# A change to a kernel

A Trainium2 kernel in raw Bass. Each change is traced through the code before it is run; then its result is given, and at the end why.

## The inputs

From the reference program:

~~~python
kernel_name = 'mk_perceiver_d4_seqx_r4_d6ad29'
~~~

The reference program's inputs, by name, type and shape:

~~~text
x: float32 [1, 128, 512]
ctx_2048: float32 [1, 12544, 512]
mask_BxSx4224_bf0: bool [1, 128, 1056]
mask_BxS2_bk0: bool [1, 12544]
mask_1xSxS2_ff0: float32 [1, 128, 12544]
L0_xattn_wq: float32 [512, 512]
L0_xattn_wk: float32 [512, 512]
L0_xattn_wv: float32 [512, 512]
L0_xattn_wo: float32 [512, 512]
L0_attn_wq_idx: float32 [512, 2048]
L0_attn_wk_idx: float32 [512, 128]
L0_attn_w_iw: float32 [512, 16]
L0_attn_wq: float32 [512, 2048]
L0_attn_wk: float32 [512, 128]
L0_attn_wv: float32 [512, 128]
L0_attn_wo: float32 [2048, 512]
L0_ffn_Wr: float32 [16, 512]
L0_ffn_br: float32 [16]
L0_ffn_W1: float32 [2048, 512]
L0_ffn_W2: float32 [512, 2048]
L1_attn_W_in: float32 [512, 1536]
L1_attn_b_in: float32 [1536]
L1_attn_W_out: float32 [512, 512]
L1_attn_b_out: float32 [512]
L1_attn_gamma: float32 [512]
L1_attn_beta: float32 [512]
L1_ffn_base_W: float32 [512, 512]
L1_ffn_router_W: float32 [32, 512]
L1_ffn_A: float32 [64, 512]
L1_ffn_B: float32 [512, 64]
L1_ffn_biases: float32 [64]
L2_xattn_Wq: float32 [512, 2048]
L2_xattn_bq: float32 [2048]
L2_xattn_Wk: float32 [512, 512]
L2_xattn_bk: float32 [512]
L2_xattn_Wv: float32 [512, 512]
L2_xattn_bv: float32 [512]
L2_xattn_Wo: float32 [2048, 512]
L2_xattn_qn_w: float32 [128]
L2_xattn_kn_w: float32 [128]
L2_attn_wq: float32 [512, 512]
L2_attn_bq: float32 [512]
L2_attn_wk: float32 [512, 512]
L2_attn_bk: float32 [512]
L2_attn_wv: float32 [512, 512]
L2_attn_bv: float32 [512]
L2_attn_wo: float32 [512, 512]
L2_attn_bo: float32 [512]
L2_ffn_W1: float32 [2048, 512]
L2_ffn_W2: float32 [512, 2048]
L2_ffn_W3: float32 [2048, 512]
L3_xattn_Wq: float32 [512, 512]
L3_xattn_Wk: float32 [512, 512]
L3_xattn_Wv: float32 [512, 512]
L3_attn_Wq: float32 [512, 2048]
L3_attn_Wk: float32 [512, 2048]
L3_attn_Wv: float32 [512, 2048]
L3_attn_Wo: float32 [2048, 512]
L3_attn_betas: float32 [1, 16, 1, 128]
L3_ffn_w_router: float32 [512]
L3_ffn_wq: float32 [512, 2048]
L3_ffn_bq: float32 [2048]
L3_ffn_wk: float32 [512, 1024]
L3_ffn_bk: float32 [1024]
L3_ffn_wv: float32 [512, 1024]
L3_ffn_bv: float32 [1024]
L3_ffn_wo: float32 [2048, 512]
L3_ffn_w_gate: float32 [512, 2048]
L3_ffn_w_up: float32 [512, 2048]
L3_ffn_w_down: float32 [2048, 512]
L3_ffn_ln1_w: float32 [512]
L3_ffn_ln2_w: float32 [512]
~~~

## The kernel

This version passes the check below. Parts that the changes do not touch are left out, as marked.

~~~python
from contextlib import ExitStack, contextmanager
import concourse.bass as bass
import numpy as np
from concourse import mybir
F32 = mybir.dt.float32
F32R = mybir.dt.float32r
U8 = mybir.dt.uint8
ALU = mybir.AluOpType
ACT = mybir.ActivationFunctionType
X = mybir.AxisListType.X
P = 128
D = 512
DC = D // P
KV = 12544
# ... lines 15 to 17 left out
GROUPS = KV // GROUP
# ... lines 19 to 68 left out
class WeightRing:
    def __init__(self, core, dram, start=0):
        self.names = [name for name, n in UNITS for _ in range(n)][start:]
        self.total = len(self.names)
        self.dram = [dram[start + u].rearrange("p (c n) -> p c n", c=DC) for u in range(self.total)]
# ... lines 74 to 77 left out
    def load(self, sp, n):
        sp.dma_start(self.slots[:, n % RING], self.dram[n]).then_inc(self.landed[n % RING], 16)
# ... lines 80 to 85 left out
class Core:
    def __init__(self, nc, ctx, dram):
        self.nc, self.ctx, self.dram = nc, ctx, dram
        self.sems, self.serial = {}, 0
    def sbuf(self, name, shape, dt=F32):
        return self.ctx.enter_context(self.nc.sbuf_tensor(name, shape, dt))
# ... lines 92 to 105 left out
    def scratch(self, **shapes):
        with ExitStack() as stack:
            self.serial += 1
            yield [stack.enter_context(self.nc.sbuf_tensor(f"{k}_{self.serial}", v, F32)) for k, v in shapes.items()]
def norm_stage(core, src, dst, dstT, eps, rms=False, gain=None, shift=None, loads=(), scale=1.0):
    nc, ps, c = core.nc, core.psum, core
    with core.scratch(stats=[P, 6], moments=[P, 2], spread=[P, 1], rstd=[P, 1], square=[P, D]) as (
        stats, moments, spread, rstd, square,
    ), core.stage() as block:
        @block.sync
        def _(sp):
            for to, frm in loads:
                sp.dma_start(to, frm).then_inc(c.sem("operands_landed"), 16)
            if loads:
                sp.wait_ge(c.sem("operands_landed"), 16 * len(loads))
        @block.vector
        def _(dve):
            link = Chain(dve, c.sem("dve_chain"))
            if rms:
                link(nc.vector.tensor_tensor(square[:, :], src, src, ALU.mult))
                link(nc.vector.tensor_reduce(moments[:, 1:2], square[:, :], X, ALU.add))
# ... lines 127 to 139 left out
            if loads:
                dve.wait_ge(c.sem("operands_landed"), 16 * len(loads))
# ... lines 142 to 163 left out
def transpose_stage(core, rows, cols, n, scale=1.0):
    nc, ps, c = core.nc, core.psum, core
# ... lines 166 to 183 left out
def rows_stage(core, aT, units, evacuate, on_scalar=False, after=None):
    nc, ps, c = core.nc, core.psum, core
# ... lines 186 to 216 left out
def cols_stage(core, aT, units, outT, scale=1.0):
    nc, ps, c = core.nc, core.psum, core
# ... lines 219 to 240 left out
def down_stage(core, hT, units, evacuate, freed=()):
    nc, ps, c = core.nc, core.psum, core
# ... lines 243 to 260 left out
def heads_stage(core, q, k, v, mask, scale, out, value_rows=P):
    nc, ps, c = core.nc, core.psum, core
    G = HEADS // 4
    with core.scratch(scores0=[P, 4, P], scores1=[P, 4, P], probsT0=[P, 4, P], probsT1=[P, 4, P],
                      neg_max=[P, HEADS], total=[P, HEADS], inverse=[P, HEADS]) as (
        scores0, scores1, probsT0, probsT1, neg_max, total, inverse,
    ), core.stage() as block:
# ... lines 268 to 298 left out
        def _(dve):
            link = Chain(dve, c.sem("dve_chain"))
            def add_mask(g):
# ... lines 302 to 304 left out
                link(nc.vector.scalar_tensor_tensor(
                    out=scores[g % 2][:, :, :], in0=ps[g % 2][:, :].rearrange("p (j t) -> p j t", j=4), scalar=scale,
                    in1=mask.unsqueeze(1).to_broadcast([P, 4, P]), op0=ALU.mult, op1=ALU.add))
                nc.vector.tensor_reduce(neg_max[:, 4 * g:4 * g + 4], scores[g % 2][:, :, :], X, ALU.max,
# ... lines 309 to 344 left out
def wide_stage(core, qT, out, own_kT=None, own_v=None, seen=None):
    nc, ps, c = core.nc, core.psum, core
    pieces = ((0, 3), (3, 5), (5, PER))
    with core.scratch(rows0=[P, PER, D], rows1=[P, PER, D], row_parts=[P, 2, PER, D], col_parts=[P, 2, DC, GROUP],
                      q_parts=[P, 2, DC, P], probs=[P, 2, TILE], probT_parts=[P, 2, PER * P], seen_scores=[P, 2, TILE],
                      unseen=[P, 2, TILE], acc=[P, D], own_p=[P, P], own_pT=[P, P], top=[P, 1], neg0=[P, 1],
                      neg1=[P, 1], decay0=[P, 1], decay1=[P, 1], part0=[P, 1], part1=[P, 1], total=[P, 1]) as (
        rows0, rows1, row_parts, col_parts, q_parts, probs, probT_parts, seen_scores, unseen, acc, own_p, own_pT,
        top, neg0, neg1, decay0, decay1, part0, part1, total,
    ), core.stage() as block:
# ... lines 355 to 359 left out
        def seen_of(g):
            return seen[:, bass.ds(g * GROUP, GROUP)].rearrange("p (a n) -> p a n", a=2)
        @block.sync
        def _(sp):
            for b in range(2):
                for p, (k0, k1) in enumerate(pieces):
                    sp.dma_start(rows[b][:, k0:k1, :], core.dram["ctx_rows"][b, :, k0:k1, :]).then_inc(
                        c.sem(f"rows_landed_{b}_{p}"), 16)
            with sp.Fori(0, GROUPS // 2 - 1) as i:
                for b in range(2):
                    for p, (k0, k1) in enumerate(pieces):
                        sp.wait_ge(c.sem("row_lo_ready"), i * (2 * PER) + (b * PER + k1))
                        sp.dma_start(rows[b][:, k0:k1, :], core.dram["ctx_rows"][
# ... lines 373 to 434 left out
        def _(dve):
            link = Chain(dve, c.sem("dve_chain"))
            def maximum(b, g):
                dve.wait_ge(c.sem("scores_ready"), g + 1)
                if seen is None:
# ... lines 440 to 493 left out
            else:
                dve.wait_ge(c.sem("own_step"), 1)
                nc.vector.tensor_reduce(neg[1][:, :], ps[7][:, 0:P], X, ALU.max, negate=True).then_inc(
# ... lines 497 to 503 left out
            nc.vector.tensor_scalar(out, acc[:, :], top[:, 0:1], None, ALU.mult)
        @block.scalar
        def _(act):
            def column_hi(b, n, k):
                act.wait_ge(c.sem("columns_ready"), n * PER + (k + 1))
                nc.scalar.copy(short(col_parts[:, 0, :, k * P:(k + 1) * P]), columns_bank(b, k).rearrange(
                    "p (c t) -> p c t", c=DC)).then_inc(c.sem("col_hi_ready"), 1)
            def row_hi(b, g, k, weigh):
                if weigh:
                    act.wait_ge(c.sem("chunk_weighed"), (g - 1) * PER + (k + 1))
                nc.scalar.copy(short(row_parts[:, 0, k, :]), rows[b][:, k, :]).then_inc(c.sem("row_hi_ready"), 1)
            def exps(b, g):
                act.wait_ge(c.sem("max_ready"), g + 1)
                nc.scalar.activation(decay[b][:, :], neg[1 - b][:, :], ACT.Exp, scale=-1.0, bias=neg[b][:, 0:1])
                act.wait_ge(c.sem("probs_transposed"), g + 1)
                nc.scalar.activation(probs[:, :, :], scores if seen is None else probs[:, :, :], ACT.Exp,
                                     bias=neg[b][:, 0:1], accum_out=part[b][:, :]).then_inc(c.sem("probs_ready"), 1)
            def step(b, g, attend, prepare, weigh):
                if attend and seen is not None:
                    act.wait_ge(c.sem("topped"), g + 1)
                    nc.scalar.activation(unseen[:, :, :], seen_of(g), ACT.Copy, scale=1e30, bias=-1e30).then_inc(
                        c.sem("unseen_ready"), 1)
                for k in range(PER):
                    if prepare:
                        column_hi(1 - b, g + 1, k)
                    if attend and k == 4:
                        exps(b, g)
                    if attend and k % 2 == 1:
                        row_hi(b, g, k // 2, weigh)
                if attend:
                    act.wait_ge(c.sem("probs_transposed"), g + 2)
                    nc.scalar.copy(short(probT_parts[:, 0, :]), probsT).then_inc(c.sem("probT_hi_ready"), 1)
                    for k in range(PER // 2, PER):
                        row_hi(b, g, k, weigh)
            nc.scalar.copy(short(q_parts[:, 0, :, :]), qT[:, :, :]).then_inc(c.sem("q_hi_ready"), 1)
            if own_kT is not None:
                act.wait_ge(c.sem("own_max_ready"), 1)
                nc.scalar.activation(own_p[:, :], ps[7][:, 0:P], ACT.Exp, bias=neg[1][:, 0:1],
                                     accum_out=total[:, :]).then_inc(c.sem("own_probs_ready"), 1)
                act.wait_ge(c.sem("own_step"), 2)
                nc.scalar.copy(own_pT[:, :], ps[7][:, P:2 * P]).then_inc(c.sem("own_probsT_ready"), 1)
            over_steps(act, step)
def add_to_x(core):
    def evacuate(bank, link):
        link(core.nc.vector.tensor_tensor(core.x, core.x, bank, ALU.add))
    return evacuate
def l0_xattn(core):
    ring, nc = core.ring, core.nc
    with core.scratch(xn=[P, D], xnT=[P, DC, P], qT=[P, DC, P], kT=[P, DC, P], v=[P, D],
                      o=[P, D]) as (xn, xnT, qT, kT, v, o):
        norm_stage(core, core.x, xn[:, :], xnT[:, :, :], 1e-5)
        cols_stage(core, xnT, ring.take("L0_xattn_wq"), qT, scale=D ** -0.5)
        cols_stage(core, xnT, ring.take("L0_xattn_wk"), kT)
        rows_stage(core, xnT, ring.take("L0_xattn_wv"), lambda j, bank, link: nc.vector.tensor_copy(v[:, :], bank))
        wide_stage(core, qT, o[:, :], own_kT=kT, own_v=v[:, :])
        transpose_stage(core, o, qT, DC)
        down_stage(core, qT, ring.take("L0_xattn_wo"), add_to_x(core))
def small_products_stage(core, aT, products, evacuate, refills=()):
    nc, c = core.nc, core
    with core.stage() as block:
        @block.tensor
        def _(pe):
            for out, kind, w in products:
                for i in range(DC):
                    lhsT, rhs = (aT[:, i, :], w[:, i, :]) if kind == "rows" else (w[:, i, :], aT[:, i, :])
                    last = nc.tensor.matmul(out, lhsT, rhs, start=(i == 0), stop=(i == DC - 1))
            last.then_inc(c.sem("products_ready"), 1)
        @block.vector
        def _(dve):
            dve.wait_ge(c.sem("products_ready"), 1)
            evacuate(Chain(dve, c.sem("dve_chain")))
def chain_stage(core, steps):
    c = core
    with core.stage() as block:
        def run(engine, name):
            for n, (who, step) in enumerate(steps):
                if who == name:
                    if n:
                        engine.wait_ge(c.sem("step_done"), n)
                    step().then_inc(c.sem("step_done"), 1)
# ... lines 584 to 589 stand in the diff
    wk_idx, wk, wv, w_iw = small[:, :, 0:P], small[:, :, P:2 * P], small[:, :, 2 * P:3 * P], small[:, :, 3 * P:]
    hadamard = core.table["hadamard"]
    K = 64
    with core.scratch(xn=[P, D], xnT=[P, DC, P], qT=[P, HEADS, P], oT=[P, HEADS, P], keysT=[P, P], kT=[P, P],
                      v=[P, P], head_weight=[P, HEADS], index=[P, P], work=[P, P], top8=[P, 8], mask=[P, P]) as (
        xn, xnT, qT, oT, keysT, kT, v, head_weight, index, work, top8, mask,
    ):
        norm_stage(core, core.x, xn[:, :], xnT[:, :, :], 1e-5,
                   loads=[(core.operands[:, 0:DC * 400], core.dram["L0_attn_small"])])
        cols_stage(core, xnT, ring.take("L0_attn_wq_idx"), oT)
        def evacuate(link):
            nc.vector.tensor_copy(keysT[:, :], ps[0][:, 0:P])
            nc.vector.tensor_copy(kT[:, :], ps[1][:, 0:P])
            nc.vector.tensor_copy(v[:, :], ps[2][:, 0:P])
            link(nc.vector.tensor_copy(head_weight[:, :], ps[3][:, 0:HEADS]))
        small_products_stage(core, xnT, [(ps[0][:, 0:P], "cols", wk_idx), (ps[1][:, 0:P], "cols", wk),
                                         (ps[2][:, 0:P], "rows", wv), (ps[3][:, 0:HEADS], "rows", w_iw)], evacuate)
        with core.stage() as block:
            @block.tensor
            def _(pe):
                for g in range(4):
                    nc.tensor.matmul(ps[g][:, :], hadamard, oT[:, 4 * g:4 * g + 4, :].rearrange("p h t -> p (h t)"),
                                     start=True, stop=True).then_inc(c.sem("transform_ready"), 1)
                nc.tensor.matmul(ps[4][:, 0:P], hadamard, keysT[:, :], start=True, stop=True).then_inc(
                    c.sem("transform_ready"), 1)
            @block.scalar
            def _(act):
                for g in range(4):
                    act.wait_ge(c.sem("transform_ready"), g + 1)
                    nc.scalar.activation(qT[:, 4 * g:4 * g + 4, :].rearrange("p h t -> p (h t)"), ps[g][:, :],
                                         ACT.Copy, scale=P ** -0.5)
            @block.vector
            def _(dve):
                dve.wait_ge(c.sem("transform_ready"), 5)
                nc.vector.tensor_scalar(keysT[:, :], ps[4][:, 0:P], P ** -0.5, None, ALU.mult)
        with core.stage() as block:
            @block.tensor
            def _(pe):
                for h in range(HEADS):
                    last = nc.tensor.matmul(ps[h // 4][:, (h % 4) * P:(h % 4 + 1) * P], qT[:, h, :], keysT[:, :],
                                            start=True, stop=True)
                    if h % 4 == 3:
                        last.then_inc(c.sem("logits_ready"), 1)
            @block.scalar
            def _(act):
                for g in range(4):
                    act.wait_ge(c.sem("logits_ready"), g + 1)
                    nc.scalar.activation(oT[:, 4 * g:4 * g + 4, :].rearrange("p h t -> p (h t)"), ps[g][:, :],
                                         ACT.Relu).then_inc(c.sem("relu_ready"), 1)
            @block.vector
            def _(dve):
                link = Chain(dve, c.sem("dve_chain"))
                link(nc.vector.memset(index[:, :], 0.0))
                for h in range(HEADS):
                    dve.wait_ge(c.sem("relu_ready"), h // 4 + 1)
                    link(nc.vector.scalar_tensor_tensor(out=index[:, :], in0=oT[:, h, :],
                                                        scalar=head_weight[:, h:h + 1], in1=index[:, :],
                                                        op0=ALU.mult, op1=ALU.add))
                link(nc.vector.tensor_tensor(index[:, :], index[:, :], core.table["causal"], ALU.add))
                link(nc.vector.tensor_copy(work[:, :], index[:, :]))
                for _ in range(K // 8):
                    link(nc.vector.max(top8[:, :], work[:, :]))
                    link(nc.vector.match_replace(work[:, :], top8[:, :], work[:, :], TAKEN))
                link(nc.vector.tensor_scalar(index[:, :], index[:, :], NEG / 2, None, ALU.is_gt))
                link(nc.vector.scalar_tensor_tensor(out=mask[:, :], in0=work[:, :], scalar=TAKEN / 2,
                                                    in1=index[:, :], op0=ALU.is_le, op1=ALU.mult))
                link(nc.vector.tensor_scalar(mask[:, :], mask[:, :], 1.0, -NEG, ALU.subtract, ALU.mult))
        cols_stage(core, xnT, ring.take("L0_attn_wq"), qT)
        heads_stage(core, lambda h: qT[:, h, :], lambda h: kT[:, :], lambda h: v[:, :], mask[:, :], P ** -0.5,
                    lambda g, bank: nc.scalar.copy(oT[:, 4 * g:4 * g + 4, :].rearrange("p h t -> p (h t)"), bank[:, :]))
        down_stage(core, oT, ring.take("L0_attn_wo"), add_to_x(core))
def l0_ffn(core):
    ring, nc, ps = core.ring, core.nc, core.psum
    router = core.operands[:, 0:DC * 16].rearrange("p (c n) -> p c n", c=DC)
    bias = core.operands[:, DC * 16:DC * 16 + 16]
    E, PAD = 16, 8
    with core.scratch(xn=[P, D], xnT=[P, DC, P], h=[P, HEADS, P], hT=[P, HEADS, P], prob=[P, E + PAD],
                      left=[P, E + PAD], top8=[P, 8], neg_max=[P, 1], chosen=[P, E]) as (
        xn, xnT, h, hT, prob, left, top8, neg_max, chosen,
    ):
        norm_stage(core, core.x, xn[:, :], xnT[:, :, :], 1e-5,
                   loads=[(core.operands[:, 0:DC * 16], core.dram["L0_ffn_small"]),
                          (bias, core.dram["L0_ffn_rows"].partition_broadcast(P))])
        def evacuate(link):
            link(nc.vector.tensor_tensor(prob[:, 0:E], ps[0][:, 0:E], bias, ALU.add))
        small_products_stage(core, xnT, [(ps[0][:, 0:E], "rows", router)], evacuate)
        chain_stage(core, [
            ("vector", lambda: nc.vector.tensor_reduce(neg_max[:, :], prob[:, 0:E], X, ALU.max, negate=True)),
            ("scalar", lambda: nc.scalar.activation(prob[:, 0:E], prob[:, 0:E], ACT.Exp, bias=neg_max[:, 0:1])),
            ("vector", lambda: nc.vector.memset(prob[:, E:E + PAD], -1.0)),
            ("vector", lambda: nc.vector.max(top8[:, :], prob[:, :])),
            ("vector", lambda: nc.vector.memset(top8[:, 4:8], -1.0)),
            ("vector", lambda: nc.vector.match_replace(left[:, :], top8[:, :], prob[:, :], TAKEN)),
            ("vector", lambda: nc.vector.tensor_scalar(chosen[:, :], left[:, 0:E], TAKEN / 2, None, ALU.is_le)),
        ])
        rows_stage(core, xnT, ring.take("L0_ffn_W1"),
                   lambda j, bank, link: nc.scalar.activation(h[:, 4 * j:4 * j + 4, :].rearrange("p e t -> p (e t)"),
                                                              bank, ACT.Gelu),
                   on_scalar=True,
                   after=lambda link: link(nc.vector.tensor_tensor(
                       h[:, :, :], h[:, :, :], chosen[:, :].unsqueeze(2).to_broadcast([P, E, P]), ALU.mult)))
        transpose_stage(core, h[:, :, :].rearrange("p e t -> p (e t)"), hT, HEADS)
# ... lines 692 to 707 stand in the diff
    V = nc.vector.tensor_tensor
    return [
        ("vector", lambda: V(t[0], first, cos, ALU.mult)),
        ("vector", lambda: V(t[1], second, sin, ALU.mult)),
        ("vector", lambda: V(t[2], second, cos, ALU.mult)),
        ("vector", lambda: V(t[3], first, sin, ALU.mult)),
        ("vector", lambda: V(first, t[0], t[1], ALU.subtract)),
        ("vector", lambda: V(second, t[2], t[3], ALU.add)),
    ]
def head_norm_steps(core, rows, heads, width, eps, square, sums, mean=True):
    nc = core.nc
    r3 = rows.rearrange("p (h d) -> p h d", h=heads)
    s3 = square.rearrange("p (h d) -> p h d", h=heads)
    return [
        ("vector", lambda: nc.vector.tensor_tensor(square, rows, rows, ALU.mult)),
        ("vector", lambda: nc.vector.tensor_reduce(sums, s3, X, ALU.add)),
        ("vector", lambda: nc.vector.tensor_scalar(sums, sums, 1.0 / width if mean else 1.0, eps, ALU.mult, ALU.add)),
        ("gpsimd", lambda: nc.gpsimd.tensor_tensor(sums, sums, core.minus_half[:, 0:heads], ALU.pow)),
        ("vector", lambda: nc.vector.tensor_tensor(r3, r3, sums.unsqueeze(2).to_broadcast([P, heads, width]),
                                                   ALU.mult)),
    ]
def l1_attn(core):
    ring, nc, ps, c = core.ring, core.nc, core.psum, core
    ops = core.operands
    b_in, b_out, gamma, beta = ops[:, 0:3 * D], ops[:, 3 * D:4 * D], ops[:, 4 * D:5 * D], ops[:, 5 * D:6 * D]
    R = D // 2
    cos, sin = core.table["cos1"], core.table["sin1"]
    with core.scratch(xn=[P, D], xnT=[P, DC, P], xg=[P, D], xgT=[P, DC, P], qkv=[P, 3 * D], square=[P, D],
                      turn=[P, 4, R // 2], sums=[P, 1], y=[P, D]) as (xn, xnT, xg, xgT, qkv, square, turn, sums, y):
        norm_stage(core, core.x, xn[:, :], xnT[:, :, :], 1e-5,
                   loads=[(ops[:, 0:6 * D], core.dram["L1_attn_rows"].partition_broadcast(P))])
        norm_stage(core, xn[:, :], xg[:, :], xgT[:, :, :], 1e-5, gain=gamma, shift=beta)
        rows_stage(core, xgT, ring.take("L1_attn_W_in"),
                   lambda j, bank, link: nc.vector.tensor_tensor(qkv[:, j * D:(j + 1) * D], bank,
                                                                 b_in[:, j * D:(j + 1) * D], ALU.add))
        steps = []
        for part in (1, 2):
            rows = qkv[:, part * D:(part + 1) * D]
            pairs = rows[:, 0:R].rearrange("p (i two) -> p i two", two=2)
            steps += rotation_steps(core, pairs[:, :, 0], pairs[:, :, 1], cos, sin, [turn[:, i, :] for i in range(4)])
            steps += head_norm_steps(core, rows, 1, D, 0.0, square[:, :], sums[:, :], mean=False)
        steps.append(("vector", lambda: nc.vector.tensor_tensor(y[:, :], qkv[:, D:2 * D], qkv[:, 2 * D:3 * D], ALU.mult)))
        chain_stage(core, steps)
        with core.stage() as block:
            @block.tensor
            def _(pe):
                nc.tensor.matmul(ps[0][:, :], core.ones, y[:, :], start=True, stop=True).then_inc(
                    c.sem("token_sum_ready"), 1)
            @block.vector
            def _(dve):
                link = Chain(dve, c.sem("dve_chain"))
                dve.wait_ge(c.sem("token_sum_ready"), 1)
                link(nc.vector.tensor_scalar(square[:, :], ps[0][:, :], 0.5, 0.5, ALU.mult, ALU.add))
                link(nc.vector.tensor_tensor(y[:, :], square[:, :], qkv[:, 0:D], ALU.mult))
                link(nc.vector.tensor_tensor(core.x, core.x, xn[:, :], ALU.add))
                link(nc.vector.tensor_tensor(core.x, core.x, b_out, ALU.add))
        transpose_stage(core, y, xgT, DC)
        down_stage(core, xgT, ring.take("L1_attn_W_out"), add_to_x(core))
def l1_ffn(core):
    ring, nc, ps, c = core.ring, core.nc, core.psum, core
    R, K = 64, 8
    ops = core.operands
    small = ops[:, 0:DC * 96].rearrange("p (c n) -> p c n", c=DC)
    upT, biases = ops[0:R, 384:384 + D], ops[:, 896:896 + R]
    with core.scratch(xn=[P, D], xnT=[P, DC, P], sig=[P, R // 2], logits=[P, R], mid=[P, R], top8=[P, 8], left=[P, R],
                      total=[P, 1], midT=[R, P]) as (xn, xnT, sig, logits, mid, top8, left, total, midT):
        norm_stage(core, core.x, xn[:, :], xnT[:, :, :], 1e-5,
                   loads=[(ops[:, 0:384], core.dram["L1_ffn_small"]), (upT, core.dram["L1_ffn_BT"]),
                          (biases, core.dram["L1_ffn_rows"].partition_broadcast(P))])
        def evacuate(link):
            nc.vector.tensor_copy(sig[:, :], ps[0][:, 0:R // 2])
            link(nc.vector.tensor_copy(mid[:, :], ps[0][:, R // 2:R // 2 + R]))
        small_products_stage(core, xnT, [(ps[0][:, 0:96], "rows", small)], evacuate)
        l3, b3 = logits[:, :].rearrange("p (r two) -> p r two", two=2), biases.rearrange("p (r two) -> p r two", two=2)
        V = nc.vector
        chain_stage(core, [
            ("scalar", lambda: nc.scalar.activation(sig[:, :], sig[:, :], ACT.Sigmoid)),
            ("vector", lambda: V.tensor_tensor(l3, sig[:, :].unsqueeze(2).to_broadcast([P, R // 2, 2]), b3, ALU.add)),
            ("vector", lambda: V.max(top8[:, :], logits[:, :])),
            ("vector", lambda: V.match_replace(left[:, :], top8[:, :], logits[:, :], TAKEN)),
            ("vector", lambda: V.tensor_reduce(total[:, :], top8[:, :], X, ALU.add)),
# ... lines 789 to 822 left out
        self.before = {h: ("values" if h % 2 else "keys", h // 2) for h in range(2 * PER)}
        self.after = {2 * j + 2: ("keysT", j) for j in range(PER)}
# ... lines 825 to 837 left out
def grouped_stage(core, qT, wk, wv, bk, acc, total):
    nc, c, ps = core.nc, core, core.psum
    side = SideBank()
    with core.scratch(ctx0=[P, DC, P], ctx1=[P, DC, P], parts0=[P, 2, DC, P], parts1=[P, 2, DC, P],
                      w=[P, 2, 2, DC, D], keysT0=[P, KVH, GROUP], keysT1=[P, KVH, GROUP],
                      values0=[P, PER, D], values1=[P, PER, D], mask0=[P, 2, TILE], mask1=[P, 2, TILE],
                      probs0=[P, 2, TILE], probs1=[P, 2, TILE], probsT0=[P, PER, P], probsT1=[P, PER, P],
                      keys0=[P, D], keys1=[P, D], square=[P, D], sumsq=[P, KVH], rnorm=[P, KVH],
                      top=[P, HEADS], neg0=[P, HEADS], neg1=[P, HEADS], decay0=[P, HEADS], decay1=[P, HEADS],
# ... lines 847 to 849 left out
    ), core.stage() as block:
        ctxT, keysT, values, mask = [ctx0, ctx1], [keysT0, keysT1], [values0, values1], [mask0, mask1]
        probs, probsT, keys, neg = [probs0, probs1], [probsT0, probsT1], [keys0, keys1], [neg0, neg1]
        decay, part, parts = [decay0, decay1], [part0, part1], [parts0, parts1]
        dram, units = core.dram, (wk, wv)
        @block.sync
        def _(sp):
            def load_mask(b, g, masked):
                sp.wait_ge(c.sem("scores_masked"), masked * HEADS + 2)
                sp.dma_start(mask[b][:, :, :].rearrange("p a n -> p (a n)"),
                             dram["score_mask"][bass.ds(g, 1)].rearrange("a p n -> (a p) n")).then_inc(
                    c.sem(f"mask_landed_{b}"), 16)
            def two_groups(i, chunks):
                for m in range(chunks):
                    sp.wait_ge(c.sem("ctx_lo_ready"), i * (2 * PER) + (m + 1))
                    sp.dma_start(ctxT[m % 2][:, :, :], dram["ctxT_chunks"][bass.ds(
# ... lines 866 to 871 left out
            for b in range(2):
                sp.dma_start(ctxT[b][:, :, :], dram["ctxT_chunks"][b]).then_inc(c.sem(f"ctxT_landed_{b}"), 16)
# ... lines 874 to 945 left out
        def _(dve):
# ... lines 947 to 953 left out
            def spread_of_keys(g, j):
                dve.wait_ge(c.sem("keys_squared"), g * PER + (j + 1))
                nc.vector.tensor_reduce(sumsq[:, :], square[:, :].rearrange("p (h d) -> p h d", h=KVH), X,
# ... lines 957 to 969 left out
            def mask_scores(b, h, g):
# ... lines 971 to 973 left out
                nc.vector.tensor_tensor_reduce(
                    out=probs[h % 2][:, :, :], in0=core.banks[:, 2 * (h % 2):2 * (h % 2) + 2, 0:TILE],
                    in1=mask[b][:, :, :], scale=1.0, scalar=-3e38, op0=ALU.add, op1=ALU.max,
# ... lines 977 to 1081 left out
def l2_xattn(core):
# ... lines 1083 to 1086 left out
    rows = core.dram["L2_xattn_rows"]
    V = nc.vector
    with core.scratch(qT=[P, HEADS, P], acc=[P, HEADS, P], total=[P, HEADS]) as (qT, acc, total):
        with core.scratch(xn=[P, D], xnT=[P, DC, P], q=[P, HEADS * P], square=[P, HEADS * P], sums=[P, HEADS],
                          bias=[P, HEADS * P]) as (xn, xnT, q, square, sums, bias):
            norm_stage(core, core.x, xn[:, :], xnT[:, :, :], 1e-5,
                       loads=[(ops, rows[0:2 * D + 2 * P].partition_broadcast(P)),
                              (bias[:, :], rows[2 * D + 2 * P:2 * D + 2 * P + HEADS * P].partition_broadcast(P))])
# ... lines 1095 to 1116 left out
def l2_attn(core):
# ... lines 1118 to 1120 left out
    V = nc.vector
    with core.scratch(xn=[P, D], xnT=[P, DC, P], q=[P, D], k=[P, D], v=[P, D], qT=[P, DC, P], kT=[P, DC, P],
                      own_qT=[P, HEADS, P], oT=[P, DC, P]) as (xn, xnT, q, k, v, qT, kT, own_qT, oT):
        norm_stage(core, core.x, xn[:, :], xnT[:, :, :], 1e-5,
                   loads=[(ops, core.dram["L2_attn_rows"].partition_broadcast(P))])
# ... lines 1126 to 1140 left out
def l2_ffn(core):
    ring, nc, ps, c = core.ring, core.nc, core.psum, core
    F = 2048
    V = nc.vector
    with core.scratch(xn=[P, D], xnT=[P, DC, P], h=[P, F], other=[P, F], hT=[P, HEADS, P], outT=[P, HEADS, P]) as (
        xn, xnT, h, other, hT, outT,
    ):
# ... lines 1148 to 1177 left out
def narrow_stage(core, own_qT, wkeys, wvalues):
    nc, c, ps = core.nc, core, core.psum
    chunks = KV // P
    with core.scratch(ctx0=[P, DC, P], ctx1=[P, DC, P], parts0=[P, 2, DC, P], parts1=[P, 2, DC, P],
                      keysT0=[P, 8, P], keysT1=[P, 8, P], values0=[P, NARROW, 32], values1=[P, NARROW, 32],
                      probs0=[P, 4, D], probs1=[P, 4, D], keys=[P, D], key_parts=[P, HEADS, 2, 32], square=[P, D],
                      sumsq=[P, NARROW], rnorm=[P, NARROW], w=[P, 2, 2, DC, D]) as (
        ctx0, ctx1, parts0, parts1, keysT0, keysT1, values0, values1, probs0, probs1, keys, key_parts, square,
        sumsq, rnorm, w,
    ), core.stage() as block:
# ... lines 1188 to 1193 left out
        def _(sp):
            chunk_of = core.dram["ctxT_chunks"]
# ... lines 1196 to 1273 left out
        def _(dve):
# ... lines 1275 to 1278 left out
            def chunk(b, g, attend, prepare):
# ... lines 1280 to 1283 left out
                nc.vector.tensor_reduce(sumsq[:, :], square[:, :].rearrange("p (h d) -> p h d", h=NARROW), X,
# ... lines 1285 to 1363 left out
def l3_xattn(core):
    ring, nc, ps, c = core.ring, core.nc, core.psum, core
    V = nc.vector
    with core.scratch(own_qT=[P, 8, 2, 2, P], outT=[P, 8, P], out=[P, D], inverse=[P, 8, 4]) as (
        own_qT, outT, out, inverse,
    ):
        with core.scratch(xn=[P, D], xnT=[P, DC, P], q=[P, D], square=[P, D], sums=[P, NARROW], twice=[P, 2 * D],
                          qT=[P, 8, P], own=[P, 2, 8, P]) as (xn, xnT, q, square, sums, twice, qT, own):
# ... lines 1372 to 1416 left out
def l3_attn(core):
    ring, nc, ps, c = core.ring, core.nc, core.psum, core
    V = nc.vector
    F = HEADS * P
    rest = core.operands[:, 0:HEADS]
    with core.scratch(xn=[P, D], xnT=[P, DC, P], qT=[P, HEADS, P], kT=[P, HEADS, P], v=[P, F],
                      oT=[P, HEADS, P]) as (xn, xnT, qT, kT, v, oT):
        norm_stage(core, core.x, xn[:, :], xnT[:, :, :], 1e-5, loads=[(rest, core.dram["L3_attn_betas"])])
# ... lines 1425 to 1441 left out
def l3_ffn(core):
    ring, nc, ps, c = core.ring, core.nc, core.psum, core
    V = nc.vector
# ... lines 1445 to 1449 left out
    with core.scratch(xn=[P, D], xnT=[P, DC, P], score=[P, 1], score_all=[P, P], row=[P, P], left=[P, P], top8=[P, 8],
                      chosen=[P, 1], gate=[P, 1], mask=[P, P], x1=[P, D], h2=[P, D], h2T=[P, DC, P]) as (
        xn, xnT, score, score_all, row, left, top8, chosen, gate, mask, x1, h2, h2T,
    ):
        norm_stage(core, core.x, xn[:, :], xnT[:, :, :], 1e-5,
                   loads=[(ops, core.dram["L3_ffn_rows"].partition_broadcast(P))])
        chain_stage(core, [
            ("vector", lambda: V.tensor_tensor(x1[:, :], xn[:, :], router, ALU.mult)),
            ("vector", lambda: V.tensor_reduce(score[:, :], x1[:, :], X, ALU.add)),
# ... lines 1459 to 1461 left out
        with core.stage() as block:
# ... lines 1463 to 1466 left out
            def _(dve):
# ... lines 1468 to 1474 left out
                link(V.tensor_scalar(mask[:, :], row[:, :], 1.0, -NEG, ALU.subtract, ALU.mult))
                link(V.tensor_tensor(mask[:, :], mask[:, :], core.table["causal"], ALU.min))
                link(V.tensor_tensor(row[:, :], row[:, :], core.ident, ALU.mult))
                link(V.tensor_reduce(chosen[:, :], row[:, :], X, ALU.add))
                link(V.tensor_tensor(gate[:, :], gate[:, :], chosen[:, :], ALU.mult))
        with core.scratch(h=[P, D], hT=[P, DC, P], q=[P, F], k=[P, KV_HEADS * P], v=[P, KV_HEADS * P],
                          qT=[P, HEADS, P], kT=[P, KV_HEADS, P], turn=[P, 2 * F], oT=[P, HEADS, P]) as (
            h, hT, q, k, v, qT, kT, turn, oT,
        ):
# ... lines 1484 to 1499 left out
            heads_stage(core, lambda i: qT[:, i, :], lambda i: kT[:, i // 2, :],
                        lambda i: v[:, (i // 2) * P:(i // 2 + 1) * P], mask[:, :], P ** -0.5,
# ... lines 1502 to 1505 left out
        with core.scratch(up=[P, F], upT=[P, HEADS, P]) as (up, upT):
# ... lines 1507 to 1521 left out
def build(nc, dram, first=0, last=12):
    with ExitStack() as ctx:
        core = Core(nc, ctx, dram)
        core.banks = ctx.enter_context(nc.psum_tensor("banks", [P, 8, D], F32))
        core.psum = [core.banks[:, i, :] for i in range(8)]
# ... lines 1527 to 1530 left out
        core.ring = WeightRing(core, dram["weights"], names.index(s))
        x = core.sbuf("x", [P, D])
        zeros = core.sbuf("zeros", [P, D])
        ones = core.sbuf("ones", [P, P])
        half = core.sbuf("minus_half", [P, 32])
        tables = core.sbuf("tables", [P, TABLES])
        core.x, core.zeros, core.ones, core.minus_half = x[:, :], zeros, ones[:, :], half
        core.table = {name: tables[:, a:b] for name, (a, b) in TABLE_AT.items()}
        core.ident = core.table["identity"]
        with core.stage() as block:
            @block.sync
            def _(sp):
                sp.dma_start(x[:, :], dram["x"]).then_inc(core.sem("x_landed"), 16)
                sp.dma_start(tables[:, :], dram["tables"]).then_inc(core.sem("x_landed"), 16)
# ... lines 1545 to 1548 left out
            def _(dve):
                nc.vector.memset(zeros[:, :], 0.0)
                nc.vector.memset(ones[:, :], 1.0)
# ... lines 1552 to 1556 left out
        with core.stage() as block:
            @block.sync
            def _(sp):
                sp.dma_start(dram["out"], x[:, :]).then_inc(core.sem("out_stored"), 16)
# ... lines 1561 to 1606 left out
def layout(a):
# ... lines 1608 to 1618 left out
    return {
# ... lines 1620 to 1622 left out
        "ctxT_chunks": np.ascontiguousarray(ctx.reshape(KV // P, P, DC, P).transpose(0, 3, 2, 1)),
# ... lines 1624 to 1627 left out
        "memory_mask": a["mask_BxS2_bk0"].reshape(KV),
    }
def kernel(**inputs):
# ... lines 1631 to 1635 left out
    dram = {n: nc.dram_tensor(f"in_{n}", v.shape, mybir.dt.from_np(v.dtype), kind="ExternalInput").ap()
            for n, v in arrays.items()}
    dram["out"] = nc.dram_tensor("out_x", (P, D), F32, kind="ExternalOutput").ap()
    build(nc, dram)
    got = run_bass_kernel_spmd(nc, [{f"in_{n}": v for n, v in arrays.items()}], core_ids=[0])
    return np.asarray(got.results[0]["out_x"]).reshape(1, P, D)
~~~

## The check

Each version is built for the chip and then run in the instruction-level simulator with its race detector on. The run must end, and the outputs must be finite and agree with the reference within bounds. A version can fail by a data race, a semaphore race, a deadlock, NaN or inf, wrong values, a read of memory that it has not written, or a refusal by the build. The simulator fills memory that was never written with NaN and refuses most reads of bytes that still belong to an earlier tile. The race detector takes semaphore waits and drains, with what follows from them, as order. Queue order serves between TensorE's matmuls and transposes, except in the row-tile case below; on another engine it does not order a compute instruction's write after an earlier compute instruction's read, whatever the distance. It also counts as data races, when nothing orders them, two engines on one PSUM bank and 32-partition quadrant, reads included; two matmuls from different row tiles of one tiling mode into one bank and quadrant; and two Pool instructions in which different Q7 cores both read or both write the same 16 partitions, the cores being counted from each operand's start partition. A wait on an engine's compute instruction covers its earlier compute instructions. Most reads of SBUF or PSUM bytes last written under another tensor's name are refused, padding included.

## Change 1, to the kernel above

~~~diff
--- before.py
+++ after.py
@@ -584,6 +584,7 @@
         block.vector(lambda dve: run(dve, "vector"))
         block.scalar(lambda act: run(act, "scalar"))
         block.gpsimd(lambda pool: run(pool, "gpsimd"))
+        block.tensor(lambda pe: run(pe, "tensor"))
 def l0_attn(core):
     ring, nc, ps, c = core.ring, core.nc, core.psum, core
     small = core.operands[:, 0:DC * 400].rearrange("p (c n) -> p c n", c=DC)
@@ -692,16 +693,22 @@
         down_stage(core, hT, ring.take("L0_ffn_W2"), add_to_x(core))
 def l1_xattn(core):
     nc = core.nc
+    V = nc.vector
     with core.scratch(xn=[P, D], xnT=[P, DC, P], o=[P, D], any_seen=[P, 1]) as (
         xn, xnT, o, any_seen,
-    ), nc.sbuf_tensor("seen", [P, KV], U8) as seen:
+    ), nc.sbuf_tensor("seen", [P, KV], U8) as seen, nc.sbuf_tensor("seen_once", [P, KV // P], U8) as seen_once:
+        mask = core.dram["memory_mask"]
         norm_stage(core, core.x, xn[:, :], xnT[:, :, :], 1e-5, scale=D ** -0.5,
-                   loads=[(seen[:, :], core.dram["memory_mask"].partition_broadcast(P))])
+                   loads=[(seen[:, :], mask.partition_broadcast(P)),
+                          (seen_once[:, :], mask.rearrange("(p n) -> p n", p=P))])
         wide_stage(core, xnT, o[:, :], seen=seen)
         chain_stage(core, [
-            ("vector", lambda: nc.vector.tensor_reduce(any_seen[:, :], seen[:, :], X, ALU.max)),
-            ("vector", lambda: nc.vector.scalar_tensor_tensor(out=core.x, in0=o[:, :], scalar=any_seen[:, 0:1],
-                                                              in1=core.x, op0=ALU.mult, op1=ALU.add)),
+            ("vector", lambda: V.tensor_reduce(any_seen[:, :], seen_once[:, :], X, ALU.max)),
+            ("tensor", lambda: nc.tensor.matmul(core.psum[0][:, 0:1], core.ones, any_seen[:, :], start=True,
+                                                stop=True)),
+            ("vector", lambda: V.tensor_scalar(any_seen[:, :], core.psum[0][:, 0:1], 1.0, None, ALU.min)),
+            ("vector", lambda: V.scalar_tensor_tensor(out=core.x, in0=o[:, :], scalar=any_seen[:, 0:1],
+                                                      in1=core.x, op0=ALU.mult, op1=ALU.add)),
         ])
 def rotation_steps(core, first, second, cos, sin, t):
     nc = core.nc
~~~

### Trace

1. The diff in order.
   - `chain_stage` gains `block.tensor(lambda pe: run(pe, "tensor"))`, a fourth engine program on semaphore `step_done`. This touches every chain stage in the kernel.
   - `l1_xattn` adds `V = nc.vector` and an SBUF tensor `seen_once` of `[P, KV // P]` U8, which is 12544/128 = 98 bytes per partition.
   - The `norm_stage` call gains a second load, `seen_once[:, :]` from `mask.rearrange("(p n) -> p n", p=P)`.
   - The first chain step now reduces `seen_once` instead of `seen`.
   - A matmul step writes `core.psum[0][:, 0:1]` from `core.ones` and `any_seen`.
   - A `tensor_scalar` step takes the minimum with 1.0 back into `any_seen`. The final `scalar_tensor_tensor` is unchanged but becomes step 3.

2. Does an empty tensor program break the other chain stages? `run` loops over `steps` and emits only where `who == name`. The `l0_ffn` steps name only vector and scalar, so gpsimd is already empty there. The `l1_attn` steps name only vector and gpsimd, so scalar is empty there. A tensor program with nothing in it has the same form: no wait, no increment, no access. The count of `step_done` in those stages stays equal to the number of steps, so no wait there changes.

3. Shapes of the new load. `"memory_mask": a["mask_BxS2_bk0"].reshape(KV)` is one-dimensional with 12544 elements, and 128 × 98 = 12544 exactly. Row p is elements 98p to 98p+97, contiguous. The destination is `[128, 98]`, with partitions in dim 0 and unit steps after it. The source dtype is the one already copied into the U8 tensor `seen`, so the second destination asks for no cast that the first did not. With 128 partitions outermost on both sides, the Trainium skill's DMA page gives k = 16 engines. The descriptors are one short run per partition, far below the per-engine limit.

4. Two DMAs share `operands_landed`: can a wait pass early? The increments are 16 each and `len(loads)` is now 2. Both `sp.wait_ge(c.sem("operands_landed"), 16 * len(loads))` and the vector wait ask for 32. The DMA page warns that an intermediate value says nothing about which bytes landed. Only the full total is waited for here, and 32 is reachable only when all 16 parts of both have posted. Thus after `norm_stage` both `seen` and `seen_once` are complete, and the vector engine, the only reader of `seen_once`, has itself waited for 32. The lines of `wide_stage` shown only read `seen`, and nothing printed writes `seen_once` later.

5. Space and addresses. Growth is 98 bytes per partition before any padding. The full total cannot be formed, since ring and tables sizes are left out. Could 98, not a multiple of 4, misalign the fp32 scratch tensors allocated afterwards by `norm_stage` and `wide_stage`? The SBUF page requires an operand to start at a multiple of its element size. The printed code leaves placement to `nc.sbuf_tensor`, and its rounding is not printed; this stays a small open risk and not evidence of a fault. The name `"seen_once"` appears once, so there is no collision.

6. Run of the chain, `step_done` starting at 0.
   - n=0, vector: `V.tensor_reduce(any_seen, seen_once, X, ALU.max)` has no wait and increments to 1. U8 in and fp32 out match the form of the removed reduce. It writes all 128 partitions of `any_seen`.
   - n=1, tensor: waits for 1, then the matmul increments to 2.
   - n=2, vector: waits for 2, reads PSUM, writes `any_seen`, increments to 3.
   - n=3, vector: waits for 3, reads `any_seen` as a pointer scalar, updates `core.x`, increments to 4.
   Each wait has exactly one possible set of prior increments, because step n+1 cannot issue before step n completes. No cycle exists, and no two increments compete.

7. Memory order inside the chain. The matmul reads `any_seen` after step 0's completion, and step 2 overwrites it only after the matmul's own increment, which closes the write after read across engines. The step 2 to step 3 dependency on the vector engine is also held by a semaphore (`engine.wait_ge(c.sem("step_done"), n)`), which the vector page says a same-engine read-after-write needs. In bank 0 the tensor write and the vector read are separated by value 2, so they cannot collide.

8. Could earlier users of bank 0, or the write to `o`, overlap? The last write in `wide_stage`, `nc.vector.tensor_scalar(out, acc[:, :], top[:, 0:1], None, ALU.mult)`, carries no increment; stages are separated by `core.stage`, whose body is left out. For the bank itself a printed chain exists as well: the matmul waits on step 0, a vector instruction queued after all vector work of `wide_stage`, and a wait on an engine's compute instruction covers its earlier compute instructions. Tensor writes to the bank follow tensor queue order. A late ScalarE access to bank 0 has the stage boundary against it. `small_products_stage` already writes banks 0 to 3 right after another stage, relying on that same boundary.

9. Legality of the matmul. `core.ones` is `ones[:, :]`, `[128, 128]` fp32 in SBUF, memset to 1.0 in `build`. The moving operand `any_seen[:, :]` is `[128, 1]` fp32 in SBUF. The output is `[128, 1]` fp32 at the start of bank 0, within one bank. `start=True` makes it overwrite, so stale sums and written-bits in bank 0 do not enter. `l1_attn` uses the same stationary operand with fp32 `y`. The Trainium skill sets an upper limit of 512 columns and reports no problem with a single one beyond an issue floor.

10. Legality of the minimum. `V.tensor_scalar(any_seen, core.psum[0][:, 0:1], 1.0, None, ALU.min)` has one PSUM tensor input and an SBUF output, in the argument form used for `keysT` from `ps[4]`. VectorE may read PSUM, and only column 0, which the matmul wrote, is read.

11. Values. Formerly each partition held the maximum of all 12544 mask elements, because `seen` was broadcast. Now partition p holds the maximum over its 98. The product with ones gives every partition the count of partitions with a set element, an integer from 0 to 128 for a 0/1 mask, exact in fp32. The minimum with 1.0 gives 1 if any element is set and 0 otherwise, the same factor as before, finite in every case.

12. Weighing. No fault was found. The riskiest new access is the matmul on bank 0 with its read-back, closed by `engine.wait_ge(c.sem("step_done"), n)` on both sides and by `start=True`. The remaining doubts are the unseen placement after a 98-byte tensor and the left-out stage body. The forecast is that the version passes.

Verdict before the run: it passes the check (chance of passing: 93 in 100).

### Result

The version passed the check.

## Why change 1 passed

A near version deadlocked:

~~~text
DeadlockException: Deadlock detected!
simulate(): machine quiescent with 7 timeline(s) still parked — deadlock:
  Core 0: PL waits for SP, SP waits for PL.
  The program has branches, so an instruction said to be still to come may never run.
  Core 0: PL is stuck at I-3690 (EventSemaphore, just before kernel.py:103): barrier_Pool_Activation_PE_DVE_SP_gather (Sem96) is 3 and must be >= 4. SP I-3699 (Drain, just before kernel.py:118) would add 1, but comes 1 instruction after I-3688, where SP is stuck; 524 more instructions would add to it.
[cut]
~~~

From that version to this one:

~~~diff
--- before.py
+++ after.py
@@ -585,4 +585,5 @@
         block.scalar(lambda act: run(act, "scalar"))
         block.gpsimd(lambda pool: run(pool, "gpsimd"))
+        block.tensor(lambda pe: run(pe, "tensor"))
 def l0_attn(core):
     ring, nc, ps, c = core.ring, core.nc, core.psum, core
~~~

The place most easily broken is the new `("tensor", ...)` entry in the list given to `chain_stage`. `run` emits a step only where `who == name`, so an entry for an engine with no registered program is silently dropped, while later steps still wait by position: `engine.wait_ge(c.sem("step_done"), n)`. The line that keeps it right is `block.tensor(lambda pe: run(pe, "tensor"))`. With it, the reduce raises `step_done` to 1, the matmul waits for 1 and raises it to 2, and the minimum waits for 2.

The near version lacks just that line. The matmul is never emitted, `step_done` stays at 1, and the vector engine's step 2 waits for 2 for ever. The rule comes from the code.

The printed message shows only the consequence: Pool's `barrier_Pool_Activation_PE_DVE_SP_gather` "is 3 and must be >= 4", with SP and Pool waiting on each other. Likely the missing arrival is the vector engine's, stuck inside the chain. The message is cut and does not print that wait; the SP drain it offers as a fourth increment lies behind SP's own stuck instruction.

The values also hold: ones times the per-partition maxima, capped at 1.0, gives one common factor for a 0/1 mask.

The trace in hindsight. The forecast was right. Step 6 decided it, by walking `step_done` through 1, 2, 3, 4 with the tensor engine supplying the second increment. Step 2 showed that an empty tensor program is harmless in the other chains, but neither step said that leaving the tensor program out would strand step 2 of the chain, which is what the near version did. Recounted: 12544 / 128 = 98, two loads give 32, and four steps end `step_done` at 4.

Step 5 rested on unseen placement after the 98-byte tensor, step 8 on the left-out body of `core.stage`, step 6 on `step_done` starting at 0, and step 11 on a 0/1 mask. The pass settles these doubts for the simulator and this input only; a chip run is not run.

To carry over. When a step list dispatched by engine name gains a step for a new engine, check that the dispatcher registers a program for that name: a step filtered out takes its semaphore increment with it, while waits counted by position still expect it.
